# A change to a kernel

A Trainium2 kernel in raw Bass. Each change is traced through the code before it is run; then its result is given, and at the end why.

## The inputs

The reference program's inputs, by name, type and shape:

~~~text
x: float32 [32, 128, 512]
ctx_512: float32 [32, 128, 128]
g_xattn: float32 [1]
g_ffn: float32 [1]
L0_ffn_Wr: float32 [512, 7]
L0_ffn_br: float32 [7]
L0_ffn_gate_bias: float32 [7]
L0_ffn_Wup: float32 [7, 512, 512]
L0_ffn_bup: float32 [7, 512]
L0_ffn_Wgate: float32 [7, 512, 512]
L0_ffn_bgate: float32 [7, 512]
L0_ffn_Wdown: float32 [7, 512, 512]
L0_ffn_bdown: float32 [7, 512]
L0_ffn_Wsu: float32 [512, 512]
L0_ffn_bsu: float32 [512]
L0_ffn_Wsg: float32 [512, 512]
L0_ffn_bsg: float32 [512]
L0_ffn_Wsd: float32 [512, 512]
L0_ffn_bsd: float32 [512]
~~~

## The kernel

This version passes the check below. Parts that the changes do not touch are left out, as marked.

~~~python
import concourse.bass as bass
from concourse import mybir
from contextlib import ExitStack
import numpy as np
F32 = mybir.dt.float32
F16 = mybir.dt.float16
I32 = mybir.dt.int32
ALU = mybir.AluOpType
ACT = mybir.ActivationFunctionType
AX = mybir.AxisListType
P = 128
NB = 32
HID = 512
KT = HID // P
CTX = 128
NH = 32
NKV = 8
D = HID // NH
UNITS = 4
HPU = NH // UNITS
BLK = NH // 2
E_R = 7
E_ALL = 8
TT = 256
EPS = 1e-5
WS = 64.0
BIG = 3.0e38
STRIP = 2 * D
VW = STRIP
HPG = NH // NKV
SLOT_TILES = NB * P * 2 // TT + E_R - 1
SH_TILES = NB * P // TT
SH_A = SH_TILES // 2
N_TILES = SLOT_TILES + SH_TILES
SH_B0 = SH_A + SLOT_TILES
R_COLS = SLOT_TILES * TT // P
EARLY = NB * SH_A // SH_TILES
HOT_TILES = SH_A - 4
MID = NB * P // 2
XC = 8
ROOTS = (0, 1)
def need(eng, sem, value):
    if isinstance(value, int) and value <= 0:
        return
    eng.wait_ge(sem, value)
def program(nc, a, out):
    ctx = ExitStack()
    phase = ExitStack()
    with ctx:
        def sb(name, shape, dt, where=ctx):
            return where.enter_context(nc.sbuf_tensor(name, shape, dt))
        def sem(name):
            return ctx.enter_context(nc.semaphore(name))
        wsc = nc.dram_tensor("wsc", (E_ALL * KT, 3, P, 2 * HID), F16, kind="Internal").ap()
        xnd = nc.dram_tensor("xnd", (NB * P, 2 * HID), F16, kind="Internal").ap()
        ysl = nc.dram_tensor("ysl", (SH_B0 * TT, HID), F32, kind="Internal").ap()
        X = sb("X", [P, NB, HID], F32)
        id16 = sb("id16", [P, P], F16)
        id32 = sb("id32", [P, P], F32)
        tri = sb("tri", [P, P], F16)
        one16 = sb("one16", [P, P], F16)
# ... lines 62 to 65 left out
        ln = sb("ln", [P, 6, NB], F32)
# ... lines 67 to 113 left out
        def sa(name, shape, dt):
            return sb(name, shape, dt, phase)
        C = sa("C", [P, NB, NKV * D], F32)
        qx = sa("qx", [P, 2, HPG, NKV, STRIP], F32)
        qT = sa("qT", [P, 4, 2, HPG, P], F32)
        kT = sa("kT", [P, 4, 2, P], F32)
        negm = sa("negm", [P, 2, BLK], F32)
        negT = sa("negT", [BLK, 2, P], F32)
        Pt = sa("Pt", [P, UNITS, HPU, P], F32)
        Va = sa("Va", [P, 4, NKV, VW], F32)
        oT = sa("oT", [P, 2, HID], F32)
        rec = sa("rec", [P, 2, NH // 2], F32)
        att = sa("att", [P, 2, HID], F32)
        wst = sa("wst", [P, 2, 3, HID], F32)
# ... lines 128 to 140 left out
        PS = [ctx.enter_context(nc.psum_tensor(f"PS{i}", [P, 2, 512], F32)) for i in range(4)]
        S = {}
        for n in ("const_in wr_in id_ready vone tanh_done var1 std1 ln1_ready chain chainp "
                  "xq_ready tk_done tq0_done tq1_done kT_ready qT0_ready qT1_ready "
                  "va_ready oT_ready otr_done m_done max_done negx_done negT_ready t_done exp_done pv_done att_ready x1_ready rec_done st2_ready "
                  "w64_ready whi_ready wlo_ready "
                  "var2 std2 ln2_ready x2n_ready x2h_ready x2l_ready t2_done x2T_ready gate_done wrs_ready wrh_ready "
# ... lines 148 to 151 left out
        neg_in = [sem(f"neg_in{j}") for j in range(2)]
        x_in = [sem(f"x_in{c}") for c in range(XC)]
        c_in = [sem(f"c_in{c}") for c in range(2)]
        w_in = [sem(f"w_in{j}") for j in range(2)]
# ... lines 156 to 168 left out
        Mb, Tb = PS[0], PS[1]
        Rb = PS[2]
        Ob = PS[3]
        Rb16 = [Rb[:, j, :].bitcast(F16).rearrange("p (n c) -> p n c", c=P) for j in range(2)]
        Rb32 = [Rb[:, j, :].rearrange("p (n c) -> p n c", c=P) for j in range(2)]
        AT = Ob[:, 0, :]
        Obv = Ob[:, 1, :].rearrange("p (h c) -> p h c", c=VW)
        Obt = Ob[:, 1, :].rearrange("p (c h d) -> p c h d", c=4, h=4)
        NT = Ob[0:BLK, 1, 0:P]
        LG = PS[0][:, 0, 0:NB * 8].rearrange("p (b e) -> p b e", e=8)
        def over_batches(eng, body):
            body(0, 0, 0)
            body(0, 1, 1)
            with eng.Fori(0, (NB - 4) // 4) as i:
                for k in range(4):
                    body(2 * i + 1 + k // 2, k % 2, (k + 2) % 4)
            body(NB // 2 - 1, 0, NB % 4 + 2)
            body(NB // 2 - 1, 1, NB % 4 + 3)
        def follow(half, par, quad, n):
            b = par + n
            if isinstance(half, int) and 2 * half + b >= NB:
                return None
            return half + b // 2, b % 2, (quad + n) % 4
        def number(half, par):
            return 2 * half + par
# ... lines 194 to 197 left out
        def tokens(half, shared=None):
# ... lines 199 to 216 left out
        def _(sp):
            def load_w(b, par):
                sp.dma_start(wst[:, par, :, :], a["wall"][b]).then_inc(w_in[par], 16)
# ... lines 220 to 222 left out
            def load_rows(cs):
                for c in cs:
                    sp.dma_start(X[:, c * n:(c + 1) * n, :], xv[:, c * n:(c + 1) * n, :]).then_inc(x_in[c], 16)
# ... lines 226 to 232 left out
            sp.dma_start(gbb[:, :], a["gbias"].unsqueeze(0).to_broadcast([P, E_R])).then_inc(S["const_in"], 16)
            sp.dma_start(wr32[:, :, :], a["wr"].rearrange("(k p) e -> p k e", p=P)).then_inc(S["wr_in"], 16)
            load_rows([1, 2, 3])
            def neg_rows(half, par, quad, pair):
                sp.wait_ge(S["negT_ready"], 2 * number(half, par) + pair + 1)
                sp.dma_start(qT[D::STRIP, quad, pair, :, :], negT[:, pair, :]).then_inc(neg_in[pair], 16)
            def store_w(half, par, last):
                b = number(half, par)
                sp.wait_ge(S["wlo_ready"], b + 1)
                sp.dma_start(wsc[bass.ds(b, 1)].rearrange("o l p r -> (o p) l r"),
                             whl[:, par, :, :, :].rearrange("p l h c -> p l (h c)")).then_inc(w_out[par], 16)
                if not last:
                    load_w(b + 2, par)
            neg_rows(0, 0, 0, 0)
            load_rows([4, 5])
            sp.dma_start(C[:, n:NB, :], ctxv[:, n:NB, :]).then_inc(c_in[1], 16)
            neg_rows(0, 0, 0, 1)
            def body(half, par, quad):
                nx = follow(half, par, quad, 1)
                start = isinstance(half, int) and number(half, par) == 0
                if start:
                    load_rows([6, 7])
                if nx is not None:
                    neg_rows(*nx, 0)
                if not start:
                    pv = (half - 1, 1) if par == 0 else (half, 0)
                    store_w(*pv, nx is None)
                if nx is not None:
                    neg_rows(*nx, 1)
            over_batches(sp, body)
            def expert(i):
                return sp.value_load(etab[0:1, bass.ds(i, 1)], min_val=0, max_val=E_ALL - 1)
# ... lines 265 to 374 left out
        def _(g):
# ... lines 376 to 387 left out
            g.affine_select(out=tri[:, :], in_=one16[:, :], compare_op=ALU.is_gt, fill=0.0, base=0,
                            pattern=[[1, P]], channel_multiplier=-1).then_inc(S["id_ready"], 1)
            for par in range(2):
                g.memset(qx[:, par, :, :, D:STRIP], 0.0).then_inc(S["vone"], 1)
            g.memset(Va[:, :, :, :], 0.0).then_inc(S["vone"], 1)
            g.wait_ge(S["vone"], 3)
            g.memset(Va[:, :, :, D:D + 1], 1.0).then_inc(S["vone"], 1)
# ... lines 395 to 400 left out
            def values(half, par, quad):
                b = 2 * half + par
                need(g, S["pv_done"], 2 * (b - 3))
                g.tensor_copy(Va[:, quad, :, 0:D], C[:, bass.ds(b, 1), :].rearrange("p o (h d) -> p (o h) d", d=D)).then_inc(S["va_ready"], 1)
            def residual(half, par):
                b = 2 * half + par
                g.wait_ge(S["att_ready"], 2 * b + 2)
                xv = X[:, bass.ds(b, 1), :].rearrange("p o c -> p (o c)")
                g.tensor_tensor(xv, xv, att[:, par, :], ALU.add).then_inc(S["x1_ready"], 1)
            def weights64(half, par):
                g.wait_ge(w_in[par], 16 * (half + 1))
                if not isinstance(half, int):
                    g.nop(nofuse=True)
                g.tensor_scalar(wst[:, par, :, :], wst[:, par, :, :], WS, None, ALU.mult).then_inc(S["w64_ready"], 1)
            def weights_lo(half, par):
                b = 2 * half + par
                g.wait_ge(S["whi_ready"], b + 1)
                g.tensor_tensor(whl[:, par, :, 1, :], wst[:, par, :, :], whl[:, par, :, 0, :], ALU.subtract).then_inc(S["wlo_ready"], 1)
            g.wait_ge(c_in[0], 16)
            values(0, 0, 0)
            values(0, 1, 1)
            def body(half, par, quad):
                start = isinstance(half, int) and number(half, par) == 0
                pv = (half - 1, 1) if par == 0 else (half, 0)
                after = follow(half, par, quad, 2)
                if after is not None:
                    values(*after)
                if not start:
                    weights_lo(*pv)
                weights64(half, par)
                if not start:
                    residual(*pv)
                if isinstance(half, int) and number(half, par) == 1:
                    g.wait_ge(c_in[1], 16)
# ... lines 435 to 478 left out
        def _(act):
# ... lines 480 to 482 left out
            def root1(n, bs):
                act.wait_ge(S["var1"], n)
                act.activation(ln[:, 2, bs], mv1[:, bs, 1], ACT.Sqrt, bias=eps[:, 0:1]).then_inc(S["std1"], 1)
            root1(1, slice(0, NB // XC))
            act.wait_ge(S["ln1_ready"], 1)
            def queries(half, par):
                b = 2 * half + par
                need(act, S["tq1_done"], b - 1)
                act.activation(qx[:, par, :, :, 0:D].rearrange("p m k d -> p k m d"),
                               X[:, bass.ds(b, 1), :].rearrange("p o (k m d) -> p (o k) m d", m=HPG, d=D),
                               ACT.Identity, bias=ln[:, 1, bass.ds(b, 1)], scale=ln[:, 0, bass.ds(b, 1)]).then_inc(S["xq_ready"], 1)
            def evac_q0(half, par, quad):
                b = 2 * half + par
                act.wait_ge(S["tq0_done"], b + 1)
                act.activation(qT[:, quad, 0, :, :], Rb32[1], ACT.Copy).then_inc(S["qT0_ready"], 1)
            def exps(half, par, u):
                n = UNITS * (2 * half + par) + u
                need(act, S["pv_done"], 2 * (2 * half + par) + u // 2 - 1)
                for odd in range(2):
                    act.wait_ge(S["t_done"], 2 * n + odd + 1)
                    act.activation(Pt[:, u, odd * 4:odd * 4 + 4, :].rearrange("p h s -> p (h s)"), Tb[:, odd, :], ACT.Exp,
                                   scale=float(D) ** -0.5).then_inc(S["exp_done"], 1)
            def evac_o(half, par, hf):
                b = 2 * half + par
                act.wait_ge(S["pv_done"], 2 * b + hf + 1)
                need(act, S["otr_done"], 2 * b + hf - 1)
                act.activation(oT[:, hf, :], AT, ACT.Copy).then_inc(S["oT_ready"], 1)
            def weights_hi(half, par):
                b = 2 * half + par
                act.wait_ge(S["w64_ready"], b + 1)
                if not (isinstance(b, int) and b < 2):
                    act.wait_ge(w_out[par], 16 * half)
                act.activation(whl[:, par, :, 0, :], wst[:, par, :, :], ACT.Copy).then_inc(S["whi_ready"], 1)
            queries(0, 0)
            queries(0, 1)
            evac_q0(0, 0, 0)
            evac_q0(0, 1, 1)
            act.wait_ge(S["wrs_ready"], 1)
            act.activation(wrs[:, 0, :, :], wr32[:, :, :], ACT.Copy).then_inc(S["wrh_ready"], 1)
            def body(half, par, quad):
                after = follow(half, par, quad, 2)
                start = isinstance(half, int) and number(half, par) == 0
                if after is not None:
                    queries(*after[:2])
                exps(half, par, 0)
                if isinstance(half, int) and (half, par) == ROOTS:
                    root1(2, slice(NB // XC, NB))
                    act.wait_ge(S["ln1_ready"], 2)
                exps(half, par, 1)
                if not start:
                    evac_o(*((half - 1, 1) if par == 0 else (half, 0)), 1)
                if after is not None:
                    evac_q0(*after)
                exps(half, par, 2)
                weights_hi(half, par)
                exps(half, par, 3)
                evac_o(half, par, 0)
# ... lines 540 to 599 left out
        def _(v):
# ... lines 601 to 638 left out
                    v.wait_ge(S["ln1_ready"], 2)
                    v.wait_ge(S["wrh_ready"], 1)
                    v.tensor_tensor(wrs[:, 1, :, :], wr32[:, :, :], wrs[:, 0, :, :], ALU.subtract).then_inc(S["wrs_ready"], 1)
            def evac_k(half, par, quad):
                b = 2 * half + par
                v.wait_ge(S["tk_done"], b + 1)
                v.tensor_copy(kT[:, quad, :, :], Rb32[0][:, 0:2, :]).then_inc(S["kT_ready"], 1)
            def evac_q1(half, par, quad):
                b = 2 * half + par
                v.wait_ge(S["tq1_done"], b + 1)
                v.tensor_copy(qT[:, quad, 1, :, :], Rb32[0]).then_inc(S["qT1_ready"], 1)
            def maxes(half, par, u):
                b = number(half, par)
                if u % 2 == 0:
                    need(v, S["negx_done"], 2 * b - 1 + u // 2)
                for odd in range(2):
                    v.wait_ge(S["m_done"], 2 * (UNITS * b + u) + odd + 1)
                    s = u % 2 * 2 + odd
                    v.tensor_reduce(negm[:, u // 2, s * HPG:(s + 1) * HPG], Mb[:, odd, :].rearrange("p (j t) -> p j t", t=CTX),
                                    AX.X, ALU.max, negate=True).then_inc(S["max_done"], 1)
            def evac_neg(half, par, pair):
                b = number(half, par)
                v.wait_ge(S["negx_done"], 2 * b + pair + 1)
                need(v, neg_in[pair], 16 * b)
                v.tensor_copy(negT[:, pair, :], NT).then_inc(S["negT_ready"], 1)
            def normalise(half, par, hf):
                b = 2 * half + par
                v.wait_ge(S["otr_done"], 2 * b + hf + 1)
                v.reciprocal(rec[:, hf, :], Obv[:, :, D]).then_inc(S["rec_done"], 1)
                v.wait_ge(S["rec_done"], 2 * b + hf + 1)
                need(v, S["x1_ready"], b - 1)
                v.scalar_tensor_tensor(out=att[:, par, hf * 256:(hf + 1) * 256].rearrange("p (h d) -> p h d", d=D), in0=Obv[:, :, 0:D],
                                       scalar=tg[:, 0:1], in1=rec[:, hf, :].unsqueeze(2).to_broadcast([P, NH // 2, D]),
                                       op0=ALU.mult, op1=ALU.mult).then_inc(S["att_ready"], 1)
            def stats2(half, par):
                b = 2 * half + par
                v.wait_ge(S["x1_ready"], b + 1)
                v.bn_stats(st2[:, bass.ds(b, 1), :].rearrange("p o c -> p (o c)"),
                           X[:, bass.ds(b, 1), :].rearrange("p o c -> p (o c)")).then_inc(S["st2_ready"], 1)
            v.wait_ge(S["wr_in"], 16)
            v.tensor_scalar(wr32[:, :, :], wr32[:, :, :], WS, None, ALU.mult).then_inc(S["wrs_ready"], 1)
            evac_k(0, 0, 0)
            evac_q1(0, 0, 0)
            maxes(0, 0, 0)
            maxes(0, 0, 1)
            evac_neg(0, 0, 0)
            evac_k(0, 1, 1)
            maxes(0, 0, 2)
            maxes(0, 0, 3)
            evac_neg(0, 0, 1)
            maxes(0, 1, 0)
            evac_q1(0, 1, 1)
            def body(half, par, quad):
                nx = follow(half, par, quad, 1)
                after = follow(half, par, quad, 2)
                pv = (half - 1, 1) if par == 0 else (half, 0)
                start = isinstance(half, int) and number(half, par) == 0
                if nx is not None:
                    maxes(*nx[:2], 1)
                if not start:
                    normalise(*pv, 0)
                if after is not None:
                    evac_k(*after)
                if isinstance(half, int) and number(half, par) < 2:
                    late_stats1(number(half, par))
                if nx is not None:
                    maxes(*nx[:2], 2)
                    evac_neg(*nx[:2], 0)
                if not (isinstance(half, int) and number(half, par) < 2):
                    stats2(half - 1, par)
                if nx is not None:
                    maxes(*nx[:2], 3)
                if not start:
                    normalise(*pv, 1)
                if after is not None:
                    maxes(*after[:2], 0)
                if nx is not None:
                    evac_neg(*nx[:2], 1)
                if after is not None:
                    evac_q1(*after)
            over_batches(v, body)
            def stats_to(n, bs):
                v.wait_ge(S["st2_ready"], bs.stop)
                for b in range(bs.start, bs.stop):
                    ins = v.bn_aggr(mv2[:, b, :], st2[:, b, :])
                ins.then_inc(S["var2"], 1)
                v.wait_ge(S["std2"], n)
                v.wait_ge(S["var2"], n)
                rstd(mv2, ln2, bs).then_inc(S["ln2_ready"], 1)
                v.wait_ge(S["ln2_ready"], n)
# ... lines 729 to 747 left out
            def four(i, last):
                for k in range(4):
                    if not (last and k > 0):
                        norm2(4 * i + k + 3, (k + 3) % 4)
                    evac_x2(4 * i + k, k)
# ... lines 753 to 783 left out
            def place():
                v.wait_ge(S["rt_exp"], 1)
                v.wait_ge(S["rt_cnt"], 2)
                CNT = PS[2][:, 1, 0:NB * 8].rearrange("p (b e) -> p b e", e=8)
                RNK = PS[2][:, 0, 0:NB * 8].rearrange("p (b e) -> p b e", e=8)
# ... lines 789 to 951 left out
        def _(pe):
            pe.wait_ge(S["id_ready"], 4)
            pe.wait_ge(S["vone"], 4)
            def tr_k(half, par, quad):
                b = 2 * half + par
                pe.wait_ge(S["va_ready"], b + 1)
                need(pe, S["qT1_ready"], b)
                for g in range(2):
                    ins = pe.transpose(Rb32[0][:, g, :], Va[:, quad, 4 * g:4 * g + 4, :].rearrange("p k d -> p (k d)"), id32[:, :])
                ins.then_inc(S["tk_done"], 1)
            def tr_q(half, par, g):
                b = 2 * half + par
                if g == 0:
                    pe.wait_ge(S["xq_ready"], b + 1)
                    need(pe, S["qT0_ready"], b)
                else:
                    pe.wait_ge(S["kT_ready"], b + 1)
                for m in range(HPG):
                    ins = pe.transpose(Rb32[1 - g][:, m, :], qx[:, par, m, 4 * g:4 * g + 4, :].rearrange("p k d -> p (k d)"), id32[:, :])
                ins.then_inc(S["tq1_done"] if g else S["tq0_done"], 1)
            def strip(u, odd, rows):
                s = u % 2 * 2 + odd
                return slice(STRIP * s, STRIP * s + rows)
            def scores_max(half, par, quad, u):
                b = number(half, par)
                pe.wait_ge(S["kT_ready"], b + 1)
                pe.wait_ge(S["qT1_ready"] if u // 2 else S["qT0_ready"], b + 1)
                for odd in range(2):
                    need(pe, S["max_done"], 2 * (UNITS * b + u) + odd - 1)
                for m in range(HPG):
                    for odd in range(2):
                        rows = strip(u, odd, D)
                        ins = pe.matmul(Mb[:, odd, m * P:(m + 1) * P], qT[rows, quad, u // 2, m, :], kT[rows, quad, u // 2, :],
                                        start=True, stop=True)
                        if m == HPG - 1:
                            ins.then_inc(S["m_done"], 1)
            def scores_T(half, par, quad, u):
                b = number(half, par)
                pe.wait_ge(neg_in[u // 2], 16 * (b + 1))
                for odd in range(2):
                    need(pe, S["exp_done"], 2 * (UNITS * b + u) + odd - 1)
                    rows = strip(u, odd, D + 1)
                    pe.matmul(Tb[:, odd, :], kT[rows, quad, u // 2, :], qT[rows, quad, u // 2, :, :].rearrange("p m c -> p (m c)"),
                              start=True, stop=True).then_inc(S["t_done"], 1)
            def outputs(half, par, quad, hf):
                b = 2 * half + par
                pe.wait_ge(S["exp_done"], 2 * (UNITS * b + 2 * hf + 2))
                need(pe, S["oT_ready"], 2 * b + hf)
                for c in range(4):
                    u, odd = 2 * hf + c // 2, c % 2
                    heads = Pt[:, u, odd * HPG:(odd + 1) * HPG, :].rearrange("p m s -> p (m s)")
                    ins = pe.matmul(AT[VW * c:VW * (c + 1), :], Va[:, quad, 4 * hf + c, :], heads, start=True, stop=True)
                ins.then_inc(S["pv_done"], 1)
            def tr_o(half, par, hf):
                b = 2 * half + par
                pe.wait_ge(S["oT_ready"], 2 * b + hf + 1)
                before = 2 * b + 4 + hf
                pe.wait_ge(S["negT_ready"], min(before, 2 * NB) if isinstance(b, int) else before)
                need(pe, S["att_ready"], 2 * b + hf)
                for m in range(HPG):
                    ins = pe.transpose(Obt[:, :, m, :], oT[:, hf, m * P:(m + 1) * P], id32[:, :])
                ins.then_inc(S["otr_done"], 1)
            def tr_neg(half, par, pair):
                b = number(half, par)
                pe.wait_ge(S["max_done"], 2 * (UNITS * b + 2 * pair + 2))
                need(pe, S["negT_ready"], 2 * b + pair)
                need(pe, S["att_ready"], 2 * b - 3 + pair)
                pe.transpose(NT, negm[:, pair, :], id32[:, :]).then_inc(S["negx_done"], 1)
            tr_k(0, 0, 0)
            tr_q(0, 0, 0)
            tr_q(0, 0, 1)
            scores_max(0, 0, 0, 0)
            scores_max(0, 0, 0, 1)
            tr_neg(0, 0, 0)
            tr_k(0, 1, 1)
            tr_q(0, 1, 0)
            scores_max(0, 0, 0, 2)
            scores_max(0, 0, 0, 3)
            tr_neg(0, 0, 1)
            scores_max(0, 1, 1, 0)
            tr_q(0, 1, 1)
            def body(half, par, quad):
                nx = follow(half, par, quad, 1)
                after = follow(half, par, quad, 2)
                start = isinstance(half, int) and number(half, par) == 0
                pv = (*((half - 1, 1) if par == 0 else (half, 0)), (quad - 1) % 4)
                scores_T(half, par, quad, 0)
                if nx is not None:
                    scores_max(*nx, 1)
                if not start:
                    tr_o(*pv[:2], 0)
                if after is not None:
                    tr_k(*after)
                if not start:
                    outputs(*pv, 1)
                scores_T(half, par, quad, 1)
                if nx is not None:
                    scores_max(*nx, 2)
                    tr_neg(*nx[:2], 0)
                if after is not None:
                    tr_q(*after[:2], 0)
                scores_T(half, par, quad, 2)
                if nx is not None:
                    scores_max(*nx, 3)
                if not start:
                    tr_o(*pv[:2], 1)
                outputs(half, par, quad, 0)
                scores_T(half, par, quad, 3)
                if after is not None:
                    scores_max(*after, 0)
                if nx is not None:
                    tr_neg(*nx[:2], 1)
                if after is not None:
                    tr_q(*after[:2], 1)
            over_batches(pe, body)
            tr_o(NB // 2 - 1, 1, 0)
            outputs(NB // 2 - 1, 1, NB % 4 + 3, 1)
            tr_o(NB // 2 - 1, 1, 1)
            def tr_x2(b, k):
                pe.wait_ge(S["x2l_ready"], b + 1)
                need(pe, S["x2T_ready"], b - 1)
                for n in range(2 * KT):
                    ins = pe.transpose(Rb16[k % 2][:, n, :], xhl[:, k, n // KT, (n % KT) * P:(n % KT + 1) * P], id16[:, :])
                ins.then_inc(S["t2_done"], 1)
# ... lines 1076 to 1079 left out
                    ins = pe.matmul(PS[0][:, 0, bass.ds(b * 8, E_R)], xhT[:, k % 2, xh * KT + kt, :], wrs[:, wh, kt, :],
                                    start=(n == 0), stop=(n == len(terms) - 1))
                ins.then_inc(S["gate_done"], 1)
            pe.wait_ge(S["qT1_ready"], NB)
            pe.wait_ge(S["qT0_ready"], NB)
            pe.wait_ge(S["wrs_ready"], 2)
            pe.wait_ge(S["max_done"], 2 * UNITS * NB)
            tr_x2(0, 0)
            def four(i, last):
                for k in range(4):
                    if not (last and k == 3):
                        tr_x2(4 * i + k + 1, (k + 1) % 4)
                    gates(4 * i + k, k)
            four(0, False)
            with pe.Fori(1, NB // 4 - 1) as i:
                four(i, False)
            four(NB // 4 - 1, True)
            pe.wait_ge(S["exp_done"], 2 * UNITS * NB)
            pe.wait_ge(S["att_ready"], 2 * NB)
            def ranks():
                pe.wait_ge(S["rt_mask"], 1)
                pe.wait_ge(S["x2T_ready"], NB)
                mv = msum[:, :, :].rearrange("p b e -> p (b e)")
                pe.matmul(PS[2][:, 0, 0:NB * 8], tri[:, :], mv, start=True, stop=True).then_inc(S["rt_cnt"], 1)
                pe.matmul(PS[2][:, 1, 0:NB * 8], one16[:, :], mv, start=True, stop=True).then_inc(S["rt_cnt"], 1)
# ... lines 1105 to 1112 left out
            TERMS = [(w, x, k) for w, x in ((0, 0), (0, 1), (1, 0)) for k in range(KT)]
# ... lines 1114 to 1168 left out
def kernel(x, ctx_512, g_xattn, g_ffn, L0_ffn_Wr, L0_ffn_br, L0_ffn_gate_bias, L0_ffn_Wup, L0_ffn_bup, L0_ffn_Wgate,
# ... lines 1170 to 1185 left out
    for name, value in given.items():
        v = np.ascontiguousarray(value)
        arrays[f"in_{name}"] = v
        args[name] = nc.dram_tensor(f"in_{name}", v.shape, _mybir.dt.from_np(v.dtype), kind="ExternalInput").ap()
    out = nc.dram_tensor("out_0", (NB, P, HID), _mybir.dt.float32, kind="ExternalOutput").ap()
# ... lines 1191 to 1194 left out
~~~

## The check

Each version is built for the chip and then run in the instruction-level simulator with its race detector on. The run must end, and the outputs must be finite and agree with the reference within bounds. A version can fail by a data race, a semaphore race, a deadlock, NaN or inf, wrong values, a read of memory that it has not written, or a refusal by the build. The simulator fills memory that was never written with NaN and refuses most reads of bytes that still belong to an earlier tile.

## Change 1, to the kernel above

~~~diff
--- before.py
+++ after.py
@@ -114,11 +114,14 @@
         def sa(name, shape, dt):
             return sb(name, shape, dt, phase)
         C = sa("C", [P, NB, NKV * D], F32)
-        qx = sa("qx", [P, 2, HPG, NKV, STRIP], F32)
-        qT = sa("qT", [P, 4, 2, HPG, P], F32)
-        kT = sa("kT", [P, 4, 2, P], F32)
-        negm = sa("negm", [P, 2, BLK], F32)
-        negT = sa("negT", [BLK, 2, P], F32)
+        xn32 = sa("xn32", [P, 2, HID], F32)
+        qx = sa("qx", [P, 2, HPG, NKV, 2, D], F16)
+        kx = sa("kx", [P, 2, 2, NKV, 2, D], F16)
+        qT = sa("qT", [P, 4, 2, HPG, P], F16)
+        kT = sa("kT", [P, 4, 2, 2, P], F16)
+        negm = sa("negm", [P, 2, BLK], F16)
+        negT = sa("negT", [BLK, 2, P], F16)
+        negR = sa("negR", [P, 2, 2, HPG, P], F16)
         Pt = sa("Pt", [P, UNITS, HPU, P], F32)
         Va = sa("Va", [P, 4, NKV, VW], F32)
         oT = sa("oT", [P, 2, HID], F32)
@@ -141,7 +144,7 @@
         PS = [ctx.enter_context(nc.psum_tensor(f"PS{i}", [P, 2, 512], F32)) for i in range(4)]
         S = {}
         for n in ("const_in wr_in id_ready vone tanh_done var1 std1 ln1_ready chain chainp "
-                  "xq_ready tk_done tq0_done tq1_done kT_ready qT0_ready qT1_ready "
+                  "xn_ready kh_ready qh_ready k_split q_split tk_done tq_done kT_ready qT_ready "
                   "va_ready oT_ready otr_done m_done max_done negx_done negT_ready t_done exp_done pv_done att_ready x1_ready rec_done st2_ready "
                   "w64_ready whi_ready wlo_ready "
                   "var2 std2 ln2_ready x2n_ready x2h_ready x2l_ready t2_done x2T_ready gate_done wrs_ready wrh_ready "
@@ -170,11 +173,12 @@
         Rb = PS[2]
         Ob = PS[3]
         Rb16 = [Rb[:, j, :].bitcast(F16).rearrange("p (n c) -> p n c", c=P) for j in range(2)]
-        Rb32 = [Rb[:, j, :].rearrange("p (n c) -> p n c", c=P) for j in range(2)]
         AT = Ob[:, 0, :]
         Obv = Ob[:, 1, :].rearrange("p (h c) -> p h c", c=VW)
         Obt = Ob[:, 1, :].rearrange("p (c h d) -> p c h d", c=4, h=4)
-        NT = Ob[0:BLK, 1, 0:P]
+        Rk = Rb16[0][:, 0:4, :].rearrange("p (w g) c -> p w g c", w=2)
+        Rq = Rb16[1].rearrange("p (g m) c -> p g m c", g=2)
+        NT = Rb16[0][0:BLK, 4, :]
         LG = PS[0][:, 0, 0:NB * 8].rearrange("p (b e) -> p b e", e=8)
         def over_batches(eng, body):
             body(0, 0, 0)
@@ -233,9 +237,9 @@
             sp.dma_start(gbb[:, :], a["gbias"].unsqueeze(0).to_broadcast([P, E_R])).then_inc(S["const_in"], 16)
             sp.dma_start(wr32[:, :, :], a["wr"].rearrange("(k p) e -> p k e", p=P)).then_inc(S["wr_in"], 16)
             load_rows([1, 2, 3])
-            def neg_rows(half, par, quad, pair):
+            def neg_rows(half, par, pair):
                 sp.wait_ge(S["negT_ready"], 2 * number(half, par) + pair + 1)
-                sp.dma_start(qT[D::STRIP, quad, pair, :, :], negT[:, pair, :]).then_inc(neg_in[pair], 16)
+                sp.dma_start(negR[0::STRIP, par, pair, :, :], negT[:, pair, :]).then_inc(neg_in[pair], 16)
             def store_w(half, par, last):
                 b = number(half, par)
                 sp.wait_ge(S["wlo_ready"], b + 1)
@@ -243,22 +247,22 @@
                              whl[:, par, :, :, :].rearrange("p l h c -> p l (h c)")).then_inc(w_out[par], 16)
                 if not last:
                     load_w(b + 2, par)
-            neg_rows(0, 0, 0, 0)
+            neg_rows(0, 0, 0)
             load_rows([4, 5])
             sp.dma_start(C[:, n:NB, :], ctxv[:, n:NB, :]).then_inc(c_in[1], 16)
-            neg_rows(0, 0, 0, 1)
+            neg_rows(0, 0, 1)
             def body(half, par, quad):
                 nx = follow(half, par, quad, 1)
                 start = isinstance(half, int) and number(half, par) == 0
                 if start:
                     load_rows([6, 7])
                 if nx is not None:
-                    neg_rows(*nx, 0)
+                    neg_rows(*nx[:2], 0)
                 if not start:
                     pv = (half - 1, 1) if par == 0 else (half, 0)
                     store_w(*pv, nx is None)
                 if nx is not None:
-                    neg_rows(*nx, 1)
+                    neg_rows(*nx[:2], 1)
             over_batches(sp, body)
             def expert(i):
                 return sp.value_load(etab[0:1, bass.ds(i, 1)], min_val=0, max_val=E_ALL - 1)
@@ -388,7 +392,7 @@
             g.affine_select(out=tri[:, :], in_=one16[:, :], compare_op=ALU.is_gt, fill=0.0, base=0,
                             pattern=[[1, P]], channel_multiplier=-1).then_inc(S["id_ready"], 1)
             for par in range(2):
-                g.memset(qx[:, par, :, :, D:STRIP], 0.0).then_inc(S["vone"], 1)
+                g.memset(kx[:, par, 1, :, 1, :], 0.0).then_inc(S["vone"], 1)
             g.memset(Va[:, :, :, :], 0.0).then_inc(S["vone"], 1)
             g.wait_ge(S["vone"], 3)
             g.memset(Va[:, :, :, D:D + 1], 1.0).then_inc(S["vone"], 1)
@@ -402,16 +406,23 @@
                 b = 2 * half + par
                 need(g, S["pv_done"], 2 * (b - 3))
                 g.tensor_copy(Va[:, quad, :, 0:D], C[:, bass.ds(b, 1), :].rearrange("p o (h d) -> p (o h) d", d=D)).then_inc(S["va_ready"], 1)
+            def split_kq(half, par):
+                b = 2 * half + par
+                cv = C[:, bass.ds(b, 1), :].rearrange("p o (h d) -> p (o h) d", d=D)
+                g.wait_ge(S["kh_ready"], b + 1)
+                need(g, S["tk_done"], b - 1)
+                g.tensor_tensor(kx[:, par, 1, :, 0, :], cv, kx[:, par, 0, :, 0, :], ALU.subtract).then_inc(S["k_split"], 1)
+                g.wait_ge(S["qh_ready"], b + 1)
+                g.wait_ge(S["xn_ready"], b + 1)
+                xv = xn32[:, par, :].rearrange("p (k m d) -> p k m d", m=HPG, d=D)
+                for k in range(0, NKV, NKV):
+                    g.tensor_tensor(qx[:, par, :, :, 1, :].rearrange("p m k d -> p k m d"), xv,
+                                    qx[:, par, :, :, 0, :].rearrange("p m k d -> p k m d"), ALU.subtract).then_inc(S["q_split"], 1)
             def residual(half, par):
                 b = 2 * half + par
                 g.wait_ge(S["att_ready"], 2 * b + 2)
                 xv = X[:, bass.ds(b, 1), :].rearrange("p o c -> p (o c)")
                 g.tensor_tensor(xv, xv, att[:, par, :], ALU.add).then_inc(S["x1_ready"], 1)
-            def weights64(half, par):
-                g.wait_ge(w_in[par], 16 * (half + 1))
-                if not isinstance(half, int):
-                    g.nop(nofuse=True)
-                g.tensor_scalar(wst[:, par, :, :], wst[:, par, :, :], WS, None, ALU.mult).then_inc(S["w64_ready"], 1)
             def weights_lo(half, par):
                 b = 2 * half + par
                 g.wait_ge(S["whi_ready"], b + 1)
@@ -419,16 +430,17 @@
             g.wait_ge(c_in[0], 16)
             values(0, 0, 0)
             values(0, 1, 1)
+            split_kq(0, 0)
+            split_kq(0, 1)
             def body(half, par, quad):
                 start = isinstance(half, int) and number(half, par) == 0
                 pv = (half - 1, 1) if par == 0 else (half, 0)
                 after = follow(half, par, quad, 2)
                 if after is not None:
                     values(*after)
+                    split_kq(*after[:2])
                 if not start:
                     weights_lo(*pv)
-                weights64(half, par)
-                if not start:
                     residual(*pv)
                 if isinstance(half, int) and number(half, par) == 1:
                     g.wait_ge(c_in[1], 16)
@@ -485,23 +497,25 @@
                 act.activation(ln[:, 2, bs], mv1[:, bs, 1], ACT.Sqrt, bias=eps[:, 0:1]).then_inc(S["std1"], 1)
             root1(1, slice(0, NB // XC))
             act.wait_ge(S["ln1_ready"], 1)
-            def queries(half, par):
-                b = 2 * half + par
-                need(act, S["tq1_done"], b - 1)
-                act.activation(qx[:, par, :, :, 0:D].rearrange("p m k d -> p k m d"),
+            def high(half, par):
+                b = 2 * half + par
+                need(act, S["tk_done"], b - 1)
+                cv = C[:, bass.ds(b, 1), :].rearrange("p o (h d) -> p (o h) d", d=D)
+                act.activation(kx[:, par, 0, :, :, :], cv.unsqueeze(2).to_broadcast([P, NKV, 2, D]), ACT.Copy).then_inc(S["kh_ready"], 1)
+                need(act, S["tq_done"], b - 1)
+                act.activation(qx[:, par, :, :, 0, :].rearrange("p m k d -> p k m d"),
                                X[:, bass.ds(b, 1), :].rearrange("p o (k m d) -> p (o k) m d", m=HPG, d=D),
-                               ACT.Identity, bias=ln[:, 1, bass.ds(b, 1)], scale=ln[:, 0, bass.ds(b, 1)]).then_inc(S["xq_ready"], 1)
-            def evac_q0(half, par, quad):
-                b = 2 * half + par
-                act.wait_ge(S["tq0_done"], b + 1)
-                act.activation(qT[:, quad, 0, :, :], Rb32[1], ACT.Copy).then_inc(S["qT0_ready"], 1)
+                               ACT.Identity, bias=ln[:, 1, bass.ds(b, 1)], scale=ln[:, 0, bass.ds(b, 1)]).then_inc(S["qh_ready"], 1)
+            def evac_q(half, par, quad):
+                b = 2 * half + par
+                act.wait_ge(S["tq_done"], b + 1)
+                act.activation(qT[:, quad, :, :, :], Rq, ACT.Copy).then_inc(S["qT_ready"], 1)
             def exps(half, par, u):
                 n = UNITS * (2 * half + par) + u
                 need(act, S["pv_done"], 2 * (2 * half + par) + u // 2 - 1)
-                for odd in range(2):
-                    act.wait_ge(S["t_done"], 2 * n + odd + 1)
-                    act.activation(Pt[:, u, odd * 4:odd * 4 + 4, :].rearrange("p h s -> p (h s)"), Tb[:, odd, :], ACT.Exp,
-                                   scale=float(D) ** -0.5).then_inc(S["exp_done"], 1)
+                act.wait_ge(S["t_done"], n + 1)
+                act.activation(Pt[:, u, :, :].rearrange("p h s -> p (h s)"), Tb[:, :, :].rearrange("p o c -> p (o c)"), ACT.Exp,
+                               scale=float(D) ** -0.5).then_inc(S["exp_done"], 1)
             def evac_o(half, par, hf):
                 b = 2 * half + par
                 act.wait_ge(S["pv_done"], 2 * b + hf + 1)
@@ -513,26 +527,29 @@
                 if not (isinstance(b, int) and b < 2):
                     act.wait_ge(w_out[par], 16 * half)
                 act.activation(whl[:, par, :, 0, :], wst[:, par, :, :], ACT.Copy).then_inc(S["whi_ready"], 1)
-            queries(0, 0)
-            queries(0, 1)
-            evac_q0(0, 0, 0)
-            evac_q0(0, 1, 1)
+            act.wait_ge(S["vone"], 4)
+            act.wait_ge(c_in[0], 16)
+            high(0, 0)
+            high(0, 1)
+            evac_q(0, 0, 0)
+            evac_q(0, 1, 1)
             act.wait_ge(S["wrs_ready"], 1)
             act.activation(wrs[:, 0, :, :], wr32[:, :, :], ACT.Copy).then_inc(S["wrh_ready"], 1)
             def body(half, par, quad):
                 after = follow(half, par, quad, 2)
                 start = isinstance(half, int) and number(half, par) == 0
-                if after is not None:
-                    queries(*after[:2])
                 exps(half, par, 0)
                 if isinstance(half, int) and (half, par) == ROOTS:
                     root1(2, slice(NB // XC, NB))
                     act.wait_ge(S["ln1_ready"], 2)
+                    act.wait_ge(c_in[1], 16)
+                if after is not None:
+                    high(*after[:2])
                 exps(half, par, 1)
                 if not start:
                     evac_o(*((half - 1, 1) if par == 0 else (half, 0)), 1)
                 if after is not None:
-                    evac_q0(*after)
+                    evac_q(*after)
                 exps(half, par, 2)
                 weights_hi(half, par)
                 exps(half, par, 3)
@@ -639,23 +656,22 @@
                     v.wait_ge(S["ln1_ready"], 2)
                     v.wait_ge(S["wrh_ready"], 1)
                     v.tensor_tensor(wrs[:, 1, :, :], wr32[:, :, :], wrs[:, 0, :, :], ALU.subtract).then_inc(S["wrs_ready"], 1)
+            def norm1(half, par):
+                b = 2 * half + par
+                need(v, S["q_split"], b - 1)
+                v.tensor_scalar(xn32[:, par, :], X[:, bass.ds(b, 1), :].rearrange("p o c -> p (o c)"), ln[:, 0, bass.ds(b, 1)],
+                                ln[:, 1, bass.ds(b, 1)], ALU.mult, ALU.add).then_inc(S["xn_ready"], 1)
             def evac_k(half, par, quad):
                 b = 2 * half + par
                 v.wait_ge(S["tk_done"], b + 1)
-                v.tensor_copy(kT[:, quad, :, :], Rb32[0][:, 0:2, :]).then_inc(S["kT_ready"], 1)
-            def evac_q1(half, par, quad):
-                b = 2 * half + par
-                v.wait_ge(S["tq1_done"], b + 1)
-                v.tensor_copy(qT[:, quad, 1, :, :], Rb32[0]).then_inc(S["qT1_ready"], 1)
+                v.tensor_copy(kT[:, quad, :, :, :], Rk).then_inc(S["kT_ready"], 1)
             def maxes(half, par, u):
                 b = number(half, par)
                 if u % 2 == 0:
                     need(v, S["negx_done"], 2 * b - 1 + u // 2)
-                for odd in range(2):
-                    v.wait_ge(S["m_done"], 2 * (UNITS * b + u) + odd + 1)
-                    s = u % 2 * 2 + odd
-                    v.tensor_reduce(negm[:, u // 2, s * HPG:(s + 1) * HPG], Mb[:, odd, :].rearrange("p (j t) -> p j t", t=CTX),
-                                    AX.X, ALU.max, negate=True).then_inc(S["max_done"], 1)
+                v.wait_ge(S["m_done"], UNITS * b + u + 1)
+                v.tensor_reduce(negm[:, u // 2, u % 2 * 8:u % 2 * 8 + 8], Mb[:, :, :].rearrange("p o (m t) -> p (o m) t", t=CTX),
+                                AX.X, ALU.max, negate=True).then_inc(S["max_done"], 1)
             def evac_neg(half, par, pair):
                 b = number(half, par)
                 v.wait_ge(S["negx_done"], 2 * b + pair + 1)
@@ -675,24 +691,29 @@
                 v.wait_ge(S["x1_ready"], b + 1)
                 v.bn_stats(st2[:, bass.ds(b, 1), :].rearrange("p o c -> p (o c)"),
                            X[:, bass.ds(b, 1), :].rearrange("p o c -> p (o c)")).then_inc(S["st2_ready"], 1)
+            def weights64(half, par):
+                v.wait_ge(w_in[par], 16 * (half + 1))
+                v.tensor_scalar(wst[:, par, :, :], wst[:, par, :, :], WS, None, ALU.mult).then_inc(S["w64_ready"], 1)
+            norm1(0, 0)
+            norm1(0, 1)
             v.wait_ge(S["wr_in"], 16)
             v.tensor_scalar(wr32[:, :, :], wr32[:, :, :], WS, None, ALU.mult).then_inc(S["wrs_ready"], 1)
             evac_k(0, 0, 0)
-            evac_q1(0, 0, 0)
+            evac_k(0, 1, 1)
             maxes(0, 0, 0)
             maxes(0, 0, 1)
             evac_neg(0, 0, 0)
-            evac_k(0, 1, 1)
             maxes(0, 0, 2)
             maxes(0, 0, 3)
             evac_neg(0, 0, 1)
             maxes(0, 1, 0)
-            evac_q1(0, 1, 1)
             def body(half, par, quad):
                 nx = follow(half, par, quad, 1)
                 after = follow(half, par, quad, 2)
                 pv = (half - 1, 1) if par == 0 else (half, 0)
                 start = isinstance(half, int) and number(half, par) == 0
+                if after is not None:
+                    norm1(*after[:2])
                 if nx is not None:
                     maxes(*nx[:2], 1)
                 if not start:
@@ -703,19 +724,18 @@
                     late_stats1(number(half, par))
                 if nx is not None:
                     maxes(*nx[:2], 2)
-                    evac_neg(*nx[:2], 0)
-                if not (isinstance(half, int) and number(half, par) < 2):
-                    stats2(half - 1, par)
+                weights64(half, par)
                 if nx is not None:
                     maxes(*nx[:2], 3)
+                    evac_neg(*nx[:2], 0)
                 if not start:
                     normalise(*pv, 1)
                 if after is not None:
                     maxes(*after[:2], 0)
+                if not (isinstance(half, int) and number(half, par) < 2):
+                    stats2(half - 1, par)
                 if nx is not None:
                     evac_neg(*nx[:2], 1)
-                if after is not None:
-                    evac_q1(*after)
             over_batches(v, body)
             def stats_to(n, bs):
                 v.wait_ge(S["st2_ready"], bs.stop)
@@ -952,50 +972,56 @@
         def _(pe):
             pe.wait_ge(S["id_ready"], 4)
             pe.wait_ge(S["vone"], 4)
-            def tr_k(half, par, quad):
-                b = 2 * half + par
-                pe.wait_ge(S["va_ready"], b + 1)
-                need(pe, S["qT1_ready"], b)
+            def tr_k(half, par):
+                b = 2 * half + par
+                pe.wait_ge(S["k_split"], b + 1)
+                need(pe, S["kT_ready"], b)
+                need(pe, S["negT_ready"], 2 * b - 2)
+                for w in range(2):
+                    for g in range(2):
+                        ins = pe.transpose(Rk[:, w, g, :], kx[:, par, w, 4 * g:4 * g + 4, :, :].rearrange("p k r d -> p (k r d)"), id16[:, :])
+                ins.then_inc(S["tk_done"], 1)
+            def tr_q(half, par):
+                b = 2 * half + par
+                pe.wait_ge(S["q_split"], b + 1)
+                need(pe, S["qT_ready"], b)
                 for g in range(2):
-                    ins = pe.transpose(Rb32[0][:, g, :], Va[:, quad, 4 * g:4 * g + 4, :].rearrange("p k d -> p (k d)"), id32[:, :])
-                ins.then_inc(S["tk_done"], 1)
-            def tr_q(half, par, g):
-                b = 2 * half + par
-                if g == 0:
-                    pe.wait_ge(S["xq_ready"], b + 1)
-                    need(pe, S["qT0_ready"], b)
-                else:
-                    pe.wait_ge(S["kT_ready"], b + 1)
-                for m in range(HPG):
-                    ins = pe.transpose(Rb32[1 - g][:, m, :], qx[:, par, m, 4 * g:4 * g + 4, :].rearrange("p k d -> p (k d)"), id32[:, :])
-                ins.then_inc(S["tq1_done"] if g else S["tq0_done"], 1)
+                    for m in range(HPG):
+                        ins = pe.transpose(Rq[:, g, m, :], qx[:, par, m, 4 * g:4 * g + 4, :, :].rearrange("p k r d -> p (k r d)"), id16[:, :])
+                ins.then_inc(S["tq_done"], 1)
             def strip(u, odd, rows):
                 s = u % 2 * 2 + odd
                 return slice(STRIP * s, STRIP * s + rows)
             def scores_max(half, par, quad, u):
                 b = number(half, par)
                 pe.wait_ge(S["kT_ready"], b + 1)
-                pe.wait_ge(S["qT1_ready"] if u // 2 else S["qT0_ready"], b + 1)
-                for odd in range(2):
-                    need(pe, S["max_done"], 2 * (UNITS * b + u) + odd - 1)
+                pe.wait_ge(S["qT_ready"], b + 1)
+                need(pe, S["max_done"], UNITS * b + u)
                 for m in range(HPG):
-                    for odd in range(2):
-                        rows = strip(u, odd, D)
-                        ins = pe.matmul(Mb[:, odd, m * P:(m + 1) * P], qT[rows, quad, u // 2, m, :], kT[rows, quad, u // 2, :],
-                                        start=True, stop=True)
-                        if m == HPG - 1:
-                            ins.then_inc(S["m_done"], 1)
+                    for w, rows in ((0, STRIP), (1, D)):
+                        for odd in range(2):
+                            part = strip(u, odd, rows)
+                            ins = pe.matmul(Mb[:, odd, m * P:(m + 1) * P], qT[part, quad, u // 2, m, :], kT[part, quad, w, u // 2, :],
+                                            start=w == 0, stop=w == 1)
+                ins.then_inc(S["m_done"], 1)
             def scores_T(half, par, quad, u):
                 b = number(half, par)
                 pe.wait_ge(neg_in[u // 2], 16 * (b + 1))
+                need(pe, S["exp_done"], UNITS * b + u)
+                for w, rows in ((0, STRIP), (1, D)):
+                    for odd in range(2):
+                        part = strip(u, odd, rows)
+                        pe.matmul(Tb[:, odd, :], kT[part, quad, w, u // 2, :], qT[part, quad, u // 2, :, :].rearrange("p m c -> p (m c)"),
+                                  start=w == 0, stop=False)
                 for odd in range(2):
-                    need(pe, S["exp_done"], 2 * (UNITS * b + u) + odd - 1)
-                    rows = strip(u, odd, D + 1)
-                    pe.matmul(Tb[:, odd, :], kT[rows, quad, u // 2, :], qT[rows, quad, u // 2, :, :].rearrange("p m c -> p (m c)"),
-                              start=True, stop=True).then_inc(S["t_done"], 1)
+                    part = strip(u, odd, 1)
+                    ins = pe.matmul(Tb[:, odd, :], one16[part, :], negR[part, par, u // 2, :, :].rearrange("p m c -> p (m c)"),
+                                    start=False, stop=True)
+                ins.then_inc(S["t_done"], 1)
             def outputs(half, par, quad, hf):
                 b = 2 * half + par
-                pe.wait_ge(S["exp_done"], 2 * (UNITS * b + 2 * hf + 2))
+                pe.wait_ge(S["exp_done"], UNITS * b + 2 * hf + 2)
+                pe.wait_ge(S["va_ready"], b + 1)
                 need(pe, S["oT_ready"], 2 * b + hf)
                 for c in range(4):
                     u, odd = 2 * hf + c // 2, c % 2
@@ -1005,31 +1031,24 @@
             def tr_o(half, par, hf):
                 b = 2 * half + par
                 pe.wait_ge(S["oT_ready"], 2 * b + hf + 1)
-                before = 2 * b + 4 + hf
-                pe.wait_ge(S["negT_ready"], min(before, 2 * NB) if isinstance(b, int) else before)
                 need(pe, S["att_ready"], 2 * b + hf)
                 for m in range(HPG):
                     ins = pe.transpose(Obt[:, :, m, :], oT[:, hf, m * P:(m + 1) * P], id32[:, :])
                 ins.then_inc(S["otr_done"], 1)
             def tr_neg(half, par, pair):
                 b = number(half, par)
-                pe.wait_ge(S["max_done"], 2 * (UNITS * b + 2 * pair + 2))
+                pe.wait_ge(S["max_done"], UNITS * b + 2 * pair + 2)
                 need(pe, S["negT_ready"], 2 * b + pair)
-                need(pe, S["att_ready"], 2 * b - 3 + pair)
-                pe.transpose(NT, negm[:, pair, :], id32[:, :]).then_inc(S["negx_done"], 1)
-            tr_k(0, 0, 0)
-            tr_q(0, 0, 0)
-            tr_q(0, 0, 1)
-            scores_max(0, 0, 0, 0)
-            scores_max(0, 0, 0, 1)
-            tr_neg(0, 0, 0)
-            tr_k(0, 1, 1)
-            tr_q(0, 1, 0)
-            scores_max(0, 0, 0, 2)
-            scores_max(0, 0, 0, 3)
-            tr_neg(0, 0, 1)
+                pe.wait_ge(S["kT_ready"], min(b + 2, NB) if isinstance(b, int) else b + 2)
+                pe.transpose(NT, negm[:, pair, :], id16[:, :]).then_inc(S["negx_done"], 1)
+            for par in range(2):
+                tr_k(0, par)
+                tr_q(0, par)
+            for u in range(4):
+                scores_max(0, 0, 0, u)
+                if u % 2 == 1:
+                    tr_neg(0, 0, u // 2)
             scores_max(0, 1, 1, 0)
-            tr_q(0, 1, 1)
             def body(half, par, quad):
                 nx = follow(half, par, quad, 1)
                 after = follow(half, par, quad, 2)
@@ -1041,28 +1060,26 @@
                 if not start:
                     tr_o(*pv[:2], 0)
                 if after is not None:
-                    tr_k(*after)
-                if not start:
-                    outputs(*pv, 1)
+                    tr_k(*after[:2])
                 scores_T(half, par, quad, 1)
                 if nx is not None:
                     scores_max(*nx, 2)
-                    tr_neg(*nx[:2], 0)
+                if not start:
+                    outputs(*pv, 1)
                 if after is not None:
-                    tr_q(*after[:2], 0)
+                    tr_q(*after[:2])
                 scores_T(half, par, quad, 2)
                 if nx is not None:
                     scores_max(*nx, 3)
+                    tr_neg(*nx[:2], 0)
                 if not start:
                     tr_o(*pv[:2], 1)
-                outputs(half, par, quad, 0)
                 scores_T(half, par, quad, 3)
                 if after is not None:
                     scores_max(*after, 0)
                 if nx is not None:
                     tr_neg(*nx[:2], 1)
-                if after is not None:
-                    tr_q(*after[:2], 1)
+                outputs(half, par, quad, 0)
             over_batches(pe, body)
             tr_o(NB // 2 - 1, 1, 0)
             outputs(NB // 2 - 1, 1, NB % 4 + 3, 1)
@@ -1080,10 +1097,11 @@
                     ins = pe.matmul(PS[0][:, 0, bass.ds(b * 8, E_R)], xhT[:, k % 2, xh * KT + kt, :], wrs[:, wh, kt, :],
                                     start=(n == 0), stop=(n == len(terms) - 1))
                 ins.then_inc(S["gate_done"], 1)
-            pe.wait_ge(S["qT1_ready"], NB)
-            pe.wait_ge(S["qT0_ready"], NB)
+            pe.wait_ge(S["kT_ready"], NB)
+            pe.wait_ge(S["qT_ready"], NB)
+            pe.wait_ge(S["negT_ready"], 2 * NB)
             pe.wait_ge(S["wrs_ready"], 2)
-            pe.wait_ge(S["max_done"], 2 * UNITS * NB)
+            pe.wait_ge(S["max_done"], UNITS * NB)
             tr_x2(0, 0)
             def four(i, last):
                 for k in range(4):
@@ -1094,7 +1112,7 @@
             with pe.Fori(1, NB // 4 - 1) as i:
                 four(i, False)
             four(NB // 4 - 1, True)
-            pe.wait_ge(S["exp_done"], 2 * UNITS * NB)
+            pe.wait_ge(S["exp_done"], UNITS * NB)
             pe.wait_ge(S["att_ready"], 2 * NB)
             def ranks():
                 pe.wait_ge(S["rt_mask"], 1)
~~~

### Trace

1. The diff in order.
 - Buffers: new `xn32`, `kx`, `negR`; `qx`, `qT`, `kT`, `negm`, `negT` become F16 with new shapes.
 - Semaphores: `xq_ready`, `tq0/tq1_done`, `qT0/qT1_ready` go; `xn_ready`, `kh_ready`, `qh_ready`, `k_split`, `q_split`, `tq_done`, `qT_ready` arrive.
 - PSUM: `Rk` and `NT` share bank 0 of `PS[2]` and `Rq` takes bank 1; `NT` leaves `PS[3]`.
 - sp: `neg_rows` writes `negR[0::STRIP, par, pair]`.
 - GpSimd: memset of the `kx` low padding; `split_kq`; `weights64` leaves.
 - ScalarE: `high`, `evac_q`, one exp per unit. `high(*after[:2])` moves behind `exps(.., 0)` and behind the ROOTS block, which gains a `c_in[1]` wait.
 - VectorE: `norm1`, one reduce per unit, `weights64`; `evac_neg(.,0)` and `stats2` move.
 - TensorE: F16 transposes, two-part scores, the negative row as a third matmul, new order, halved counts, changed drain waits.

2. Arithmetic of the split. The key tile has `w=0` rows (hi, hi) and `w=1` rows (lo, 0); the query rows are (hi, lo). With STRIP=32, `w=0` gives qhi·khi + qlo·khi; with 16 rows, `w=1` gives qhi·klo. Each transpose takes 4·2·16 = 128 columns. The layout is consistent.

3. Negative row. The reduce writes columns `u%2*8 + odd*4 + m`, which is 4s+m. The DMA puts row 4s+m at partition 32s, slot m, and `strip(u, odd, 1)` starts at 32s. Rounding the maximum to F16 shifts every context entry of a head alike, so normalisation cancels it. Does `negR[par]` get overwritten early? `neg_rows(b+1, 0)` needs `negT_ready` 2b+3, thus `tr_neg(b+1,0)` on TensorE, issued after every `scores_T(b-1,.)`. The Trainium skill states that matmuls complete in program order, so those reads are over.

4. Bank 0 of `PS[2]`. Can TensorE write `Rk` while VectorE reads `NT`? `tr_k(b)` needs `kT_ready` b and `negT_ready` 2b-2, the latter being `evac_neg(b-2,1)`. At b=2 that is 2. Conversely `tr_neg(b)` waits for `kT_ready` b+2, so `evac_k(b+1)` is over; at b=31 `min` gives 32. Neither direction collides.

5. Accumulation. In `Mb` each m opens with `start` at w=0 and closes at w=1 before the next m clears that bank's bits, and the two odds use different banks. `Tb` starts once per bank and then adds twice. The skill warns about different row tiles writing one bank; the row tile of `Mb[:, 0]` changes only between units, and `need(pe, S["max_done"], UNITS*b+u)` separates them. `exp_done` does the same for `Tb`.

6. Buffer reuse in the split. `kx` high and low are guarded by `tk_done` b-1. `qx` high is guarded by `tq_done` b-1, and its low part follows through `qh_ready`. `xn32` is guarded by `q_split` b-1. Each counter gets one increment per batch, since `range(0, NKV, NKV)` runs once.

7. `norm1(0,0)` reads `ln` on VectorE. The write comes from `stats1`/`rstd`, which are left out; whether a `ln1_ready` 1 wait follows cannot be seen.

8. `weights64` on VectorE: `w_in` orders the load, and the load follows `wlo_ready`. At body b `weights_hi(b)` needs it before `exps(b,3)`; on VectorE it stands behind `maxes(b+1,2)`, which needs `scores_T(b,1)`. That path moves.

9. Run the steady pipeline for a middle batch, b=10. ScalarE runs `exps(10,0)`, then `high(12)`. GpSimd runs `split_kq(12)`, TensorE `tr_k(12)`, VectorE `evac_k(12)`, then `maxes(11,2)`. TensorE emits `scores_T(10,0)` before `tr_k(12)`, so nothing loops. The end trips skip `after`.

10. Body 0. ScalarE: `exps(0,0)`, `high(2)`, with no ROOTS block. GpSimd splits batch 2, TensorE transposes it, and VectorE passes `evac_k(2)` and then `late_stats1(0)`. This trip proceeds provided `late_stats1(0)` does not need the second root.

11. Body 1 is where `high` changed place. On ScalarE the order is `exps(1,0)`; `root1(2, ...)` with `act.wait_ge(S["var1"], 2)`; `act.wait_ge(S["ln1_ready"], 2)`; `act.wait_ge(c_in[1], 16)`; only then `high(3)`, which raises `kh_ready` to 4. Who raises `ln1_ready` to 2, and does that engine need `high(3)` first?

12. VectorE in body 1: `norm1(3)`, `maxes(2,1)`, `normalise(0,0)`, `evac_k(3)`, then `late_stats1(1)`. `evac_k(3)` waits for `tk_done` 4. That comes from `tr_k(3)`, which opens with `pe.wait_ge(S["k_split"], b + 1)` = 4. `k_split` 4 comes from `split_kq(3)`, which opens with `g.wait_ge(S["kh_ready"], b + 1)` = 4. So VectorE cannot reach `late_stats1(1)` until ScalarE has run `high(3)`.

13. The body of `late_stats1` is partly left out, so could the second `ln1_ready` come earlier? The second `ln1_ready` needs the root that ScalarE takes in body 1, after `exps(1,0)`. That exp needs `scores_T(1,0)`, hence `neg_in[0]` = 32, hence `evac_neg(1,0)`. VectorE runs `evac_neg(1,0)` in body 0 after `late_stats1(0)`, in both versions. A `late_stats1(0)` that waited for `std1` 2 would already hang the old kernel. On VectorE the increment must therefore fall in or after `late_stats1(1)`, behind `evac_k(3)`.

14. Could GpSimd raise it in its unseen lines? Those in its batch loop stand after `split_kq(3)` in body 1, which is blocked on the same `kh_ready` 4. An earlier place would again have to wait for a root taken after `exps(1,0)`; in body 0 only the unseen tail after `split_kq(2)` could hold it, and `late_stats1` is VectorE's helper, ending with `v.wait_ge(S["ln1_ready"], 2)`. That escape is improbable.

15. Why the old order was free: `queries(3)` stood before the ROOTS block, and `tr_k(3)` waited only for `va_ready` 4 from GpSimd's copy. Now the key path passes through ScalarE's `high`. The ring is ScalarE `ln1_ready` 2 → VectorE `late_stats1(1)` behind `evac_k(3)` → `tr_k(3)` → `split_kq(3)` → `high(3)` on ScalarE. All are in-order streams with waits, so no timing opens it.

16. Remaining places. `outputs(b,0)` at the end of the body still precedes `exps(b+1,0)`, which needs `pv_done` 2b+1. Removing `negT_ready` from `tr_o` fits `NT` leaving `PS[3]`. Before `tr_x2`, the `kT_ready`, `qT_ready` and `negT_ready` drains cover both banks.

17. Weighing: the layout, banks and accumulation close. The unseen wait of step 7 is only a possible race. The ring in body 1 holds on every schedule, so the forecast is a hang in the second batch.

Verdict before the run: it deadlocks (chance of passing: 8 in 100).

### Result

The version deadlocked.

~~~text
DeadlockException: Deadlock detected!
simulate(): machine quiescent with 15 timeline(s) still parked — deadlock:
  Core 0: PE waits for PL, PL waits for ACT, ACT waits for DVE, DVE waits for PE.
  The program has branches, so an instruction said to be still to come may never run.
  Core 0: PE is stuck at I-5268 (EventSemaphore, just before kernel.py:982): k_split (Sem113) is 3 and must be >= 4. PL I-1451 (TensorTensor, kerne
~~~

## Trying a fix

Step 15's ring: `tr_k(3)` at line 982 sees `k_split` at 3, not 4. PL needs `high(3)`, ACT is held in the ROOTS block, at `var1` 2 ahead of the `ln1_ready` 2 wait, DVE at `evac_k(3)`; the message is cut off where it names PL's I-1451. Batch 3 needs neither second-root value, so `high(3)` can precede the block.

~~~diff
--- before.py
+++ after.py
@@ -540,10 +540,10 @@
                 start = isinstance(half, int) and number(half, par) == 0
                 exps(half, par, 0)
+                if after is not None:
+                    high(*after[:2])
                 if isinstance(half, int) and (half, par) == ROOTS:
                     root1(2, slice(NB // XC, NB))
                     act.wait_ge(S["ln1_ready"], 2)
                     act.wait_ge(c_in[1], 16)
-                if after is not None:
-                    high(*after[:2])
                 exps(half, par, 1)
                 if not start:
~~~

In body 1 `high(3)` needs only `tk_done` and `tq_done` 2, so `kh_ready` reaches 4 and VectorE can reach `late_stats1(1)`. Batch 3 lies in the first root's slice and likely in the first part of `C`; `high(4)` still follows both waits. No count changes, and the steady order closes when walked. The remaining risk is a hidden race, such as `norm1(0,0)` reading `ln`, or wrong values later on. Chance of passing: 80 in 100.

The patched version passed the check.

The run confirms that the moved call opens the ring and that no other fault shows; the patched version was not run on a chip. It cures the fault, giving up that `root1(2, ...)` runs ahead of `high(3)`; other trips keep their order. That batch 3 lies in the first part of `C` rests on a left-out line. Calling `late_stats1(1)` before `evac_k(3)` would likely serve too, but no run tried it.

## Why change 1 failed

The code gives the rule: each engine's stream is in order, so waits that form a ring never end. In the old kernel `queries` stood before the ROOTS block, and `tr_k(3)` needed nothing that ScalarE issues behind that block, which kept these lines safe. A chip would hang too, since the same semaphore waits are never met; the Trainium skill lists unsatisfiable waits as a cause of hangs.

The trace in hindsight. The forecast was right. Steps 11 and 12 decided it, and step 13 placed the increment behind `evac_k(3)`.

Step 1 is false in giving all five F16 buffers "new shapes": only `qx` and `kT` change shape, and `qT`, `negm` and `negT` keep theirs.

Step 14 is false in "ending with `v.wait_ge(S["ln1_ready"], 2)`": the printed lines follow it with a `wrh_ready` wait and the `tensor_tensor` that raises `wrs_ready`.

Step 15 is false in "`tr_k(3)` waited only for `va_ready` 4": it also had `need(pe, S["qT1_ready"], b)`, which is 3, met by `evac_q1` of batch 2 in body 0.

Steps 7, 13 and 14 rested on left-out lines. The message's "ACT waits for DVE" shows that ScalarE, stuck ahead of `high(3)`, waits for VectorE and not for GpSimd. The possible race of step 7 is in lines that the patched version keeps, and its check reported none.

To carry over. When a producer is moved behind a wait on its own engine, follow its output through every engine to the one that meets that wait, above all in first trips with an extra one-time wait such as the ROOTS block.
